# A change to a kernel

A Trainium2 kernel in raw Bass. Each change is traced through the code before it is run; then its result is given, and at the end why.

## The inputs

From the reference program:

~~~python
kernel_name = 'mk_flamingo_gated_d2_seqx_r2_3e72f8'
~~~

The reference program's inputs, by name, type and shape:

~~~text
x: float32 [2, 2048, 512]
ctx_1024: float32 [2, 154, 512]
mask_BxSxS2_ik0: int32 [2, 2048, 154]
g_xattn: float32 [2]
g_ffn: float32 [2]
L0_xattn_wq_w: float32 [512, 512]
L0_xattn_wk_w: float32 [512, 512]
L0_xattn_wv_w: float32 [512, 512]
L0_xattn_dense_w: float32 [512, 512]
L0_xattn_wq_b: float32 [512]
L0_xattn_wk_b: float32 [512]
L0_xattn_wv_b: float32 [512]
L0_xattn_dense_b: float32 [512]
L0_ffn_W1: float32 [512, 2048]
L0_ffn_b1: float32 [2048]
L0_ffn_W2: float32 [2048, 512]
L0_ffn_b2: float32 [512]
L1_xattn_Wq: float32 [512, 512]
L1_xattn_bq: float32 [512]
L1_xattn_Wk: float32 [512, 512]
L1_xattn_bk: float32 [512]
L1_xattn_Wv: float32 [512, 512]
L1_xattn_bv: float32 [512]
L1_xattn_qn_scale: float32 [512]
L1_xattn_qn_bias: float32 [512]
L1_xattn_kn_scale: float32 [512]
L1_xattn_kn_bias: float32 [512]
L1_xattn_vn_scale: float32 [512]
L1_xattn_vn_bias: float32 [512]
L1_xattn_Wo: float32 [512, 512]
L1_xattn_bo: float32 [512]
L1_ffn_w1: float32 [512, 2048]
L1_ffn_b1: float32 [2048]
L1_ffn_w2: float32 [2048, 512]
L1_ffn_b2: float32 [512]
~~~

## The kernel

This version passes the check below. Parts that the changes do not touch are left out, as marked.

~~~python
import concourse.bass as bass
from concourse import mybir
from concourse.alu_op_type import AluOpType as ALU
from contextlib import ExitStack
from dataclasses import dataclass
import numpy as np
DT = mybir.dt
F32, F32R, BF16, F16, I32 = DT.float32, DT.float32r, DT.bfloat16, DT.float16, DT.int32
ACT = mybir.ActivationFunctionType
AX = mybir.AxisListType
B, S, D = 2, 2048, 512
KEYS, HEADS, DH = 154, 16, 32
INNER = 2048
P = 128
KT = D // P
MT = INNER // P
GH = P // DH
CHUNK = 512
QT = CHUNK // P
CPB = S // CHUNK
NCH = B * CPB
TAIL = KEYS - P
SLOT = 32
KPAD = P + SLOT
# ... lines 25 to 39 left out
class Keys:
# ... lines 41 to 46 left out
    v_tail: object
# ... lines 48 to 75 left out
def context_phase(nc, pre, w, ident, norm, wq, wd, keys):
    with ExitStack() as ctx:
# ... lines 78 to 108 left out
        rows = [slice(DH * j, DH * (j + 1)) for j in range(GH)]
        @block.sync
        def _(sp):
# ... lines 112 to 121 left out
            if norm:
# ... lines 123 to 126 left out
        small = 96 if norm else 32
        @block.scalar
        def _(act):
# ... lines 130 to 132 left out
            if norm:
                act.wait_ge(small_loaded, small)
            for b in range(B):
                for t in range(KT):
                    act.wait_ge(kT_done, b * KT + t // 2 * 2 + 2)
                    src = ps[:, 2 * b + t // 2, (t % 2) * 256:(t % 2) * 256 + KPAD]
                    if norm:
# ... lines 140 to 145 left out
            for b in range(B):
                act.wait_ge(k_scaled, b + 1)
                nc.scalar.activation(keys.hi[:, b, :, :], k_all[:, b, :, :], ACT.Copy).then_inc(k_hi, 1)
                act.wait_ge(k_hi, b + 1)
                for j in range(GH):
                    nc.scalar.activation(keys.bd[rows[j], b, :, j, :], k_all[rows[j], b, :, 0:KEYS],
                                         ACT.Copy).then_inc(bd_done, 1)
                    nc.scalar.activation(keys.tail_hi[rows[j], b, :, j, :],
                                         k_all[rows[j], b, :, P:KPAD], ACT.Copy).then_inc(bd_done, 1)
        @block.gpsimd
        def _(pool):
            nc.gpsimd.memset(keys.tail_hi[:, :, :, :, :].bitcast(F32), 0.0).then_inc(zeroed, 1)
            nc.gpsimd.memset(keys.tail_lo[:, :, :, :, :].bitcast(F32), 0.0).then_inc(zeroed, 1)
            nc.gpsimd.memset(keys.v_tail[:, :, :, :], 0.0).then_inc(zeroed, 1)
            nc.gpsimd.memset(keys.bd[:, :, :, :, :].bitcast(F32), 0.0).then_inc(zeroed, 1)
            if norm:
# ... lines 162 to 171 left out
        def _(dve):
# ... lines 173 to 177 left out
            for u in range(8):
# ... lines 179 to 181 left out
                if norm:
# ... lines 183 to 186 left out
            if norm:
# ... lines 188 to 200 left out
            for b in range(B):
                if norm:
# ... lines 203 to 205 left out
                nc.vector.tensor_copy(keys.v_main[:, b, :], nat[:, 4 + 2 * b, :]).then_inc(v_placed, 1)
                for j in range(GH):
                    v = nat[rows[j], 5 + 2 * b, :].rearrange("p (t g d) -> p t g d", t=KT, g=GH)
                    nc.vector.tensor_copy(keys.v_tail[rows[j], b, :, DH * j:DH * (j + 1)], v[:, :, j, :])\
                        .then_inc(v_placed, 1)
            for b in range(B):
                dve.wait_ge(k_shifted, KT * (b + 1))
                nc.vector.tensor_scalar(k_all[:, b, :, :], k_all[:, b, :, :], float(DH) ** -0.5, None,
                                        ALU.mult).then_inc(k_scaled, 1)
            for b in range(B):
                dve.wait_ge(k_hi, b + 1)
                nc.vector.tensor_tensor(keys.lo[:, b, :, :], k_all[:, b, :, :],
                                        keys.hi[:, b, :, :].bitcast(F32), ALU.subtract).then_inc(k_lo, 1)
                for j in range(GH):
                    dve.wait_ge(bd_done, 2 * GH * b + 2 * j + 2)
                    nc.vector.tensor_tensor(keys.tail_lo[rows[j], b, :, j, :],
                                            k_all[rows[j], b, :, P:KPAD],
                                            keys.tail_hi[rows[j], b, :, j, :].bitcast(F32),
                                            ALU.subtract).then_inc(k_lo, 1)
        @block.tensor
        def _(pe):
# ... lines 227 to 234 left out
            if norm:
# ... lines 236 to 245 left out
def attention_phase(nc, pre, w, ident, ident_bf, gate, norm, masked, wq, wd, keys, src, dst):
    with ExitStack() as ctx:
        n = Named(nc, ctx, pre + "att")
        pick = n.sb("pick", [P, 2 * KT, P], F32R)
        e_main = n.sb("e_main", [P, KT, DH])
        e_tail = n.sb("e_tail", [P, DH])
# ... lines 252 to 258 left out
        QB = 1 if norm else 2
        qT = [[n.sb(f"qT{i}_{x}", [P, KT, CHUNK], F32R) for x in ("hi", "lo")] for i in range(QB)]
        p_main = n.sb("p_main", [P, 2, GH, CHUNK])
        p_tail = n.sb("p_tail", [P, KT, CHUNK])
# ... lines 263 to 265 left out
        rs = n.sb("rs", [P, KT, QT, GH])
# ... lines 267 to 272 left out
        if norm:
# ... lines 274 to 283 left out
        bank = [n.ps(f"bank{i}", [P, 512]) for i in range(2)]
        score = n.ps("score", [P, GH, 512])
        values = n.ps("values", [P, 512])
# ... lines 287 to 291 left out
        x_stats, x_mv, x_eps, x_rstd, x_norm = (n.sem(s) for s in
                                                ("x_stats", "x_mv", "x_eps", "x_rstd", "x_norm"))
# ... lines 294 to 297 left out
        qT_ps, q_filled = n.sem("qT_ps"), n.sem("q_filled")
# ... lines 299 to 310 left out
        last = NCH - 1
        src_v = src.rearrange("(c q p) n -> c p q n", q=QT, p=P)
        dst_v = dst.rearrange("(c q p) n -> c p q n", q=QT, p=P)
        n_consts = 112 if norm else 96
        @block.sync
        def _(sp):
# ... lines 317 to 342 left out
            if norm:
# ... lines 344 to 350 left out
            for it in range(NCH):
                if it + 2 < NCH:
# ... lines 353 to 359 left out
            sp.wait_ge(stored, 16 * NCH)
        @block.gpsimd
        def _(pool):
# ... lines 363 to 383 left out
            def widen(it, ts):
                pool.wait_ge(recip_done, it + 1)
                for t in ts:
                    if KT * it + t >= RB:
                        pool.wait_ge(rT_ps, KT * it + t - RB + 1)
                    nc.gpsimd.tensor_copy(
                        r_wide[:, t % RB, :, :].rearrange("p q (j d) -> p (q j) d", j=GH),
                        rs[:, t, :, :].rearrange("p q j -> p (q j)").unsqueeze(2)
                        .broadcast_to([P, QT * GH, DH])).then_inc(widened, 1)
# ... lines 393 to 396 left out
            if norm:
# ... lines 398 to 400 left out
            for it in range(NCH):
# ... lines 402 to 404 left out
                if norm and it < last:
                    q_rstd_of(it + 1)
                if it + 2 < NCH:
                    x_rstd_of(it + 2)
                if it:
                    widen(it - 1, range(RB, KT))
            widen(last, range(KT))
            add_gate_bias(last)
        @block.scalar
        def _(act):
            act.wait_ge(consts_in, n_consts)
            for h in range(2):
                nc.scalar.activation(pick[:, h * KT:(h + 1) * KT, :],
                                     p_main[:, 0, h, :].rearrange("p (t c) -> p t c", c=P), ACT.Copy)\
                    .then_inc(pick_done, 1)
            act.wait_ge(pick_done, 2)
            def xT_front(it, ks):
                for k in ks:
                    act.wait_ge(xT_ps, KT * it + k + 1)
                    nc.scalar.activation(xT[0][:, k, :], bank[k % 2][:, :], ACT.Copy)\
                        .then_inc(xT_hi, 1)
            def q_front(it, ts):
                for t in ts:
# ... lines 428 to 435 stand in the diff
                    nc.scalar.activation(q_full[:, t % 2, :], bank[t % 2][:, :], ACT.Identity,
                                         scale=q_col[:, 0, t:t + 1], bias=q_col[:, 1, t:t + 1])\
                        .then_inc(q_filled, 1)
                    act.wait_ge(q_filled, KT * it + t + 1)
                    nc.scalar.activation(qT[0][0][:, t, :], q_full[:, t % 2, :], ACT.Copy)\
                        .then_inc(q_hi, 1)
            def neg_front(it):
                act.wait_ge(neg_ps, it + 1)
                nc.scalar.activation(negT[:, :], sums[:, :], ACT.Copy, scale=-1.0)\
                    .then_inc(neg_done, 1)
            def exps_tail(it):
                for t in range(KT):
                    act.wait_ge(score_ps, NS * it + t + 1)
                    if it:
                        act.wait_ge(p_used, KT * (it - 1) + t + 1)
                    nc.scalar.activation(p_tail[:, t, :], score[:, t, :], ACT.Exp).then_inc(exp_done, 1)
            def exps_main(it, t):
                if KT * it + t >= 2:
                    act.wait_ge(p_used, KT * it + t - 1)
                for j in range(GH):
                    act.wait_ge(score_ps, NS * it + KT + GH * t + j + 1)
                    nc.scalar.activation(p_main[:, t % 2, j, :], score[:, j, :], ACT.Exp)\
                        .then_inc(exp_done, 1)
            def c_evict(it, t):
                act.wait_ge(c_ps, KT * it + t + 1)
                if it >= 2:
                    act.wait_ge(cT_lo, KT * (it - 2) + t + 1)
                nc.scalar.activation(c_sb[:, it % 2, t, :], values[:, :], ACT.Copy).then_inc(c_out, 1)
            def s_evict(it):
                act.wait_ge(p_used, KT * it + KT)
                if it:
                    act.wait_ge(sT_ps, it)
                nc.scalar.activation(s_sb[:, :], sums[:, :], ACT.Copy).then_inc(s_out, 1)
            def cT_back(it, ts):
                for t in ts:
                    act.wait_ge(c_normed, KT * it + t + 1)
                    nc.scalar.activation(cT[0][:, t, :], c_sb[:, it % 2, t, :], ACT.Copy)\
# ... lines 473 to 479 stand in the diff
                more = it < last
                if more:
                    xT_front(it + 1, (0, 1))
                neg_front(it)
# ... lines 484 to 492 stand in the diff
                    q_front(it + 1, (2, 3))
                exps_main(it, 2)
                c_evict(it, 1)
# ... lines 496 to 507 stand in the diff
        def _(dve):
            def norm_stats(it):
                dve.wait_ge(x_loaded, 16 * it + 16)
                for q in range(QT):
                    nc.vector.bn_stats(stats[:, q, :], x_in[:, q, :]).then_inc(x_stats, 1)
                dve.wait_ge(x_stats, QT * it + QT)
                nc.vector.memset(hold[:, :], 0.0)
                for q in range(QT):
                    nc.vector.bn_aggr(mv[:, q, :], stats[:, q, :]).then_inc(x_mv, 1)
            def norm_apply(it):
                dve.wait_ge(x_rstd, it + 1)
                for q in range(QT):
                    nc.vector.tensor_scalar(x_in[:, q, :], x_in[:, q, :], mv[:, q, 0:1],
                                            rstd[:, q:q + 1], ALU.subtract, ALU.mult)\
                        .then_inc(x_norm, 1)
            def mask_front(it):
                dve.wait_ge(mask_loaded, 32 * it + 32)
                if it:
# ... lines 526 to 533 left out
            def xT_front(it):
                for k in range(KT):
                    dve.wait_ge(xT_hi, KT * it + k + 1)
                    nc.vector.tensor_tensor(xT[1][:, k, :], bank[k % 2][:, :],
                                            xT[0][:, k, :].bitcast(F32), ALU.subtract)\
                        .then_inc(xT_lo, 1)
            def q_front(it, ts):
                for t in ts:
                    hi, lo = qT[it % QB]
                    dve.wait_ge(q_hi, KT * it + t + 1)
                    nc.vector.scalar_tensor_tensor(lo[:, t, :], bank[t % 2][:, :],
                                                   q_col[:, 1, t:t + 1],
                                                   hi[:, t, :].bitcast(F32), ALU.add,
                                                   ALU.subtract).then_inc(q_lo, 1)
            def q_rows_front(it, qs):
                for q in qs:
                    dve.wait_ge(q_ps, QT * it + q + 1)
                    nc.vector.tensor_tensor(qn[:, q, :], bank[q % 2][:, :], q_rows[:, :], ALU.add)\
                        .then_inc(q_row, 1)
                    dve.wait_ge(q_row, QT * it + q + 1)
                    nc.vector.bn_stats(q_stats[:, q, :], qn[:, q, :]).then_inc(q_st, 1)
            def q_norm_stats(it):
                dve.wait_ge(q_st, QT * it + QT)
                nc.vector.memset(hold[:, :], 0.0)
                for q in range(QT):
                    nc.vector.bn_aggr(q_mv[:, q, :], q_stats[:, q, :]).then_inc(q_agg, 1)
            def q_norm_apply(it):
                dve.wait_ge(q_rs, it + 1)
                for q in range(QT):
# ... lines 563 to 570 stand in the diff
                        .then_inc(q_lo, 1)
            def max_of(it, m):
                t, q = m // QT, m % QT
                dve.wait_ge(max_ps, NM * it + m + 1)
                heads = score[:, 2 * (m % 2):2 * (m % 2) + 2, 0:2 * KEYS]\
                    .rearrange("p a (h k) -> p a h k", h=2)
                to = maxes[:, q, :].rearrange("p (j c) -> p j c", c=DH)[:, :, t]
                nc.vector.tensor_reduce(to, heads, AX.X, ALU.max).then_inc(max_done, 1)
            def c_back(it, ts):
                for t in ts:
                    u = KT * it + t
                    c = c_sb[:, it % 2, t, :]
                    dve.wait_ge(rT_ps, u + 1)
                    nc.vector.tensor_tensor(c, c, bank[t % 2][:, :], ALU.mult).then_inc(c_normed, 1)
                    if t != ts[0]:
                        lo_of(it, t - 1)
                lo_of(it, ts[-1])
            def lo_of(it, t):
# ... lines 589 to 596 left out
            def y_back(it, q):
                if q == 0:
                    dve.wait_ge(xg_done, it + 1)
                dve.wait_ge(y_ps, QT * it + q + 1)
                nc.vector.scalar_tensor_tensor(xg[:, q, :], bank[q % 2][:, :], gate, xg[:, q, :],
                                               ALU.mult, ALU.add).then_inc(y_done, 1)
            dve.wait_ge(zeroed, 4)
            norm_stats(0)
            norm_apply(0)
            dve.wait_ge(consts_in, n_consts)
            xT_front(0)
            if norm:
                q_rows_front(0, range(QT))
                q_norm_stats(0)
                q_norm_apply(0)
            else:
                q_front(0, range(KT))
            norm_stats(1)
            if masked:
# ... lines 616 to 622 stand in the diff
                max_of(0, m)
            for it in range(NCH):
                more, ahead = it < last, it + 2 < NCH
                if more:
                    xT_front(it + 1)
                if it:
                    recip_of(it - 1)
                if more:
                    for half in ((0, 1), (2, 3)):
                        if norm:
                            q_rows_front(it + 1, half)
                        else:
                            q_front(it + 1, half)
                        if ahead and not norm and half[0] == 0:
                            norm_stats(it + 2)
                    if norm:
                        q_norm_stats(it + 1)
                if ahead and norm:
                    norm_stats(it + 2)
                if more and norm:
# ... lines 643 to 665 stand in the diff
            for q in range(QT):
                y_back(last, q)
        @block.tensor
# ... lines 669 to 676 stand in the diff
                    elif it >= 3:
                        pe.wait_ge(y_done, QT * (it - 3) + 3 + k)
                    elif it:
                        pe.wait_ge(q_free, KT * (it - 1) + 3 + k)
                    for q in range(QT):
                        done = nc.tensor.transpose(bank[k % 2][:, q * P:(q + 1) * P],
                                                   x_in[:, q, k * P:(k + 1) * P], ident[:, :])
                    done.then_inc(xT_ps, 1)
            def q_front(it, ts):
                pe.wait_ge(xT_lo, KT * it + KT)
                for t in ts:
                    if t >= 2:
                        pe.wait_ge(q_row if norm else q_lo, KT * it + t - 1)
                    for k in range(KT):
                        if norm:
                            lhs = [x[:, k, t * P:(t + 1) * P] for x in xT]
                            rhs = [x[:, k * D:(k + 1) * D] for x in wq]
                        else:
                            lhs = [x[:, k * D + t * P:k * D + (t + 1) * P] for x in wq]
# ... lines 696 to 707 stand in the diff
                                                   qn[:, q, t * P:(t + 1) * P], ident[:, :])
                    done.then_inc(qT_ps, 1)
            def max_of(it, m):
                t, q, b = m // QT, m % QT, it // CPB
                if m == 0 and masked:
                    pe.wait_ge(mask_done, it + 1)
                if q == 0:
                    pe.wait_ge(q_hi, KT * it + t + 1)
                if m >= 2:
                    pe.wait_ge(max_done, NM * it + m - 1)
                elif it:
                    pe.wait_ge(exp_done, NS * it)
                for a in range(2):
                    to = score[:, 2 * (m % 2) + a, 0:2 * KEYS].rearrange("p (h k) -> p h k", h=2)
                    if masked:
                        nc.tensor.matmul(to, ident_bf[:, :], mask_add[:, q, :].unsqueeze(1)
                                         .broadcast_to([P, 2, KEYS]), start=True, stop=False)
                    done = nc.tensor.matmul(to, qT[it % QB][0][:, t, q * P:(q + 1) * P],
                                            keys.bd[:, b, t, 2 * a:2 * a + 2, :],
# ... lines 727 to 735 left out
            def scores_tail(it):
# ... lines 737 to 741 left out
                for t in range(KT):
# ... lines 743 to 745 left out
                    kt = [x[:, b, t].rearrange("p j k -> p (j k)") for x in (keys.tail_hi, keys.tail_lo)]
# ... lines 747 to 752 left out
            def scores_main(it, t):
                b = it // CPB
                rows = [slice(DH * j, DH * (j + 1)) for j in range(GH)]
                q2 = qT[it % QB]
                k2 = (keys.hi, keys.lo)
                if masked:
                    for j in range(GH):
                        pe.wait_ge(exp_done, NS * it + GH * t + j + 1)
                        nc.tensor.matmul(score[:, j, :], ident_bf[:, :], maskT_add[:, 0, :],
                                         start=True, stop=False)
                for i, (a, c) in enumerate(((0, 0), (0, 1), (1, 0))):
                    for j in range(GH):
                        if i == 0 and not masked:
                            pe.wait_ge(exp_done, NS * it + GH * t + j + 1)
                        nc.tensor.matmul(score[:, j, :], k2[a][rows[j], b, t, 0:P], q2[c][rows[j], t, :],
                                         start=i == 0 and not masked, stop=False)
                for j in range(GH):
                    nc.tensor.matmul(score[:, j, :], pick[rows[j], t, :], negT[rows[j], :],
                                     start=False, stop=True).then_inc(score_ps, 1)
            def values_of(it, t):
                b = it // CPB
                for part in range(3):
                    values_part(it, b, t, part)
            def values_part(it, b, t, part):
                if part == 0:
# ... lines 778 to 785 stand in the diff
                        done = nc.tensor.matmul(values[DH * j:DH * (j + 1), :],
                                                keys.v_main[:, b, DH * head:DH * (head + 1)],
                                                p_main[:, t % 2, j, :], start=False, stop=True,
                                                skip_group_check=True)
                    done.then_inc(c_ps, 1)
                if part == 2:
                    if t == 0 and it:
                        pe.wait_ge(recip_done, it)
                    for j in range(GH):
                        done = nc.tensor.matmul(sums[DH * j:DH * (j + 1), :], e_main[:, t, :],
                                                p_main[:, t % 2, j, :], start=t == 0,
                                                stop=t == KT - 1, skip_group_check=True)
                    if t == 0:
                        for g in range(KT):
                            done = nc.tensor.matmul(sums[DH * g:DH * (g + 1), :], e_tail[:, :],
                                                    p_tail[:, g, :], start=False, stop=False,
                                                    skip_group_check=True)
                    done.then_inc(p_used, 1)
            def sums_front(it):
                pe.wait_ge(s_out, it + 1)
                if it < last:
                    pe.wait_ge(neg_done, it + 2)
                for q in range(QT):
                    done = nc.tensor.matmul(sums[:, q * HEADS:(q + 1) * HEADS],
                                            s_sb[:, q * P:(q + 1) * P], gather[:, :],
                                            start=True, stop=True)
                done.then_inc(sT_ps, 1)
            def recips(it, ts):
                for t in ts:
                    pe.wait_ge(widened, KT * it + t + 1)
                    if t < 2 and it + 2 < NCH:
                        pe.wait_ge(q_row if norm else q_lo, KT * (it + 2) + t + 3)
# ... lines 818 to 824 stand in the diff
                        done = nc.tensor.transpose(bank[t % 2][:, q * P:(q + 1) * P],
                                                   r_wide[:, t % RB, q, :],
                                                   ident[:, :])
                    done.then_inc(rT_ps, 1)
            def y_back(it, i):
                q, k = i // KT, i % KT
                if i == 0:
                    pe.wait_ge(cT_lo, KT * it + KT)
                if k == 0 and q >= 2:
                    pe.wait_ge(y_done, QT * it + q - 1)
                done = hi_lo_matmul(nc, bank[q % 2][:, :], [x[:, k, q * P:(q + 1) * P] for x in cT],
                                    [x[:, k * D:(k + 1) * D] for x in wd], k == 0, k == KT - 1)
                if k == KT - 1:
                    done.then_inc(y_ps, 1)
            pe.wait_ge(pick_done, 2)
# ... lines 840 to 862 stand in the diff
                    q_front(it + 1, (2, 3))
                scores_main(it, 2)
                values_of(it, 1)
# ... lines 866 to 874 stand in the diff
                    if more:
# ... lines 876 to 881 stand in the diff
                    y_back(it - 1, 14)
                    y_back(it - 1, 15)
            sums_front(last)
            recips(last, range(KT))
            for i in range(KT * QT):
                y_back(last, i)
def ffn_phase(nc, pre, w, ident, gate, quantised, src, dst):
    with ExitStack() as ctx:
        n = Named(nc, ctx, pre + "ffn")
        w1 = [n.sb(f"w1_{x}", [P, MT, KT * P], F32R) for x in ("hi", "lo")]
        w2 = [n.sb(f"w2_{x}", [P, MT, D], F32R) for x in ("hi", "lo")]
        stage = n.sb("stage", [P, 2, D])
        x_in = n.sb("x_in", [P, QT, D])
        xg = n.sb("xg", [P, QT, D])
        xT = [n.sb(f"xT_{x}", [P, KT, CHUNK], F32R) for x in ("hi", "lo")]
        LAG, HB, AB = 3, 4, 3
        h = [n.sb(f"h_{x}", [P, HB, CHUNK], F32R) for x in ("hi", "lo")]
        b1 = n.sb("b1", [P, MT])
# ... lines 900 to 917 left out
        x_stats, x_mv, x_eps, x_rstd, x_norm = (n.sem(s) for s in
                                                ("x_stats", "x_mv", "x_eps", "x_rstd", "x_norm"))
# ... lines 920 to 927 left out
        last = NCH - 1
# ... lines 929 to 933 left out
        def _(sp):
# ... lines 935 to 958 left out
            for m in range(1, MT):
                weights(m)
                if m == MT // 2:
                    load(1)
            for it in range(NCH):
                if it + 2 < NCH:
# ... lines 965 to 968 left out
            sp.wait_ge(stored, 16 * NCH)
        @block.gpsimd
        def _(pool):
# ... lines 972 to 1010 left out
            for it in range(NCH):
                if it and not quantised:
                    residual(it)
                for m in range(MT):
                    if it == 0 and m + 1 < MT:
                        weights_lo(m + 1)
                    if quantised:
                        slope_of(MT * it + m)
# ... lines 1019 to 1021 left out
        def _(act):
# ... lines 1023 to 1025 left out
            def xT_front(it, ks):
                if it:
                    act.wait_ge(h_ps, MT * it)
                for k in ks:
                    act.wait_ge(xT_ps, KT * it + k + 1)
                    nc.scalar.activation(xT[0][:, k, :], tr[k % 2][:, :], ACT.Copy)\
                        .then_inc(xT_hi, 1)
            def relu_hi(u):
# ... lines 1034 to 1036 left out
                nc.scalar.activation(full[:, u % 2, :], hid[u % 2][:, :], ACT.Relu,
                                     bias=b1[:, u % MT:u % MT + 1]).then_inc(h_full, 1)
# ... lines 1039 to 1073 left out
            xT_front(0, range(KT))
            for it in range(NCH):
                for m in range(MT):
                    u = MT * it + m
                    turn = m == MT - 1 and it < last
                    if it == 0 and m + 1 < MT:
                        weights_hi(m + 1)
                    if turn:
                        xT_front(it + 1, (0, 1))
# ... lines 1083 to 1086 left out
                    if turn:
                        xT_front(it + 1, (2, 3))
                    if quantised and u:
                        rounded_hi(u - 1)
            if quantised:
                rounded_hi(MT * NCH - 1)
        @block.vector
        def _(dve):
# ... lines 1095 to 1106 left out
            def norm_apply(it):
                dve.wait_ge(x_rstd, it + 1)
                for q in range(QT):
                    nc.vector.tensor_scalar(x_in[:, q, :], x_in[:, q, :], mv[:, q, 0:1],
                                            rstd[:, q:q + 1], ALU.subtract, ALU.mult)\
                        .then_inc(x_norm, 1)
            def xT_front(it, ks):
                for k in ks:
                    dve.wait_ge(xT_hi, KT * it + k + 1)
                    nc.vector.tensor_tensor(xT[1][:, k, :], tr[k % 2][:, :],
                                            xT[0][:, k, :].bitcast(F32), ALU.subtract)\
                        .then_inc(xT_lo, 1)
# ... lines 1119 to 1123 left out
            def round_hidden(u):
# ... lines 1125 to 1127 left out
                nc.vector.tensor_scalar(full[:, u % 2, :], hid[u % 2][:, :],
                                        b1[:, u % MT:u % MT + 1], ROUND_IN, ALU.add, ALU.add)\
                    .then_inc(h_full, 1)
            def gelu(u):
                s = u % 2
                dve.wait_ge(gridded, u + 1)
                nc.vector.scalar_tensor_tensor(full[:, s, :], grid[:, s, :], ROUND_256 - ROUND_4,
                                               full[:, s, :], ALU.add, ALU.subtract)\
                    .then_inc(dist, 1)
                dve.wait_ge(dist, u + 1)
                dve.wait_ge(slope, u + 1)
                nc.vector.scalar_tensor_tensor(at_next[:, s, :], full[:, s, :], HALF_STEP,
                                               at_next[:, s, :], ALU.add, ALU.mult)\
                    .then_inc(lerp, 1)
                dve.wait_ge(lerp, u + 1)
                nc.vector.scalar_tensor_tensor(at_grid[:, u % AB, :], at_next[:, s, :], -4.0,
                                               at_grid[:, u % AB, :], ALU.mult, ALU.add)\
                    .then_inc(added, 1)
            def rounded_lo(u):
                dve.wait_ge(h_hi, u + 1)
                nc.vector.scalar_tensor_tensor(h[1][:, u % HB, :], at_grid[:, u % AB, :], -ROUND_256,
                                               h[0][:, u % HB, :].bitcast(F32), ALU.add,
                                               ALU.subtract).then_inc(h_lo, 1)
            def y_plain(it):
                dve.wait_ge(xg_done, it + 1)
                dve.wait_ge(h_used, MT * it + MT)
# ... lines 1154 to 1156 left out
            def y_add_bias(it):
                dve.wait_ge(h_used, MT * it + MT)
                if it:
                    dve.wait_ge(y_done, QT * it)
                for q in range(QT):
                    nc.vector.tensor_tensor(y_at[q], acc[q][:, :], out_bias[:, :], ALU.add)\
                        .then_inc(y_bias, 1)
            def y_rounded(it, q):
                dve.wait_ge(y_bias, QT * it + q + 1)
                nc.vector.tensor_scalar(y_at[q], y_at[q], ROUND_256, ROUND_256, ALU.add,
                                        ALU.subtract).then_inc(y_round, 1)
                dve.wait_ge(y_round, QT * it + q + 1)
                if q == 0:
                    dve.wait_ge(xg_loaded, 16 * it + 16)
                nc.vector.scalar_tensor_tensor(xg[:, q, :], y_at[q], gate, xg[:, q, :],
                                               ALU.mult, ALU.add).then_inc(y_done, 1)
            norm_stats(0)
            norm_apply(0)
            xT_front(0, range(KT))
            for it in range(NCH):
                for m in range(MT):
# ... lines 1178 to 1194 stand in the diff
                            y_rounded(it - 1, m - 2)
                    else:
                        if turn:
                            xT_front(it + 1, (0, 1))
                        relu_lo(u)
                        if turn:
                            xT_front(it + 1, (2, 3))
                        if it and m == 1:
                            y_plain(it - 1)
                    if it < last:
                        if m == 7:
                            norm_stats(it + 1)
# ... lines 1207 to 1214 stand in the diff
                    y_rounded(last, q)
            else:
                y_plain(last)
        @block.tensor
        def _(pe):
            def xT_front(it, ks):
                pe.wait_ge(x_norm, QT * it + QT)
                for k in ks:
                    if k >= 2:
                        pe.wait_ge(xT_lo, KT * it + k - 1)
                    elif it:
                        pe.wait_ge(xT_lo, KT * it + k - 1)
                    for q in range(QT):
                        done = nc.tensor.transpose(tr[k % 2][:, q * P:(q + 1) * P],
                                                   x_in[:, q, k * P:(k + 1) * P], ident[:, :])
                    done.then_inc(xT_ps, 1)
            def first_product(it, m):
                u = MT * it + m
# ... lines 1233 to 1243 left out
            def second_product(it, m):
                u = MT * it + m
                pe.wait_ge(h_lo, u + 1)
                for q in range(QT):
                    if m == 0 and it:
                        pe.wait_ge(y_bias if quantised else y_done, QT * (it - 1) + q + 1)
                    done = hi_lo_matmul(nc, acc[q][:, :],
                                        [x[:, u % HB, q * P:(q + 1) * P] for x in h],
                                        [x[:, m, :] for x in w2], m == 0, m == MT - 1)
                done.then_inc(h_used, 1)
            xT_front(0, range(KT))
            for it in range(NCH):
                for m in range(MT):
# ... lines 1257 to 1259 left out
                    elif it and m < 2:
                        second_product(it - 1, MT - 2 + m)
                    if m == MT - 2 and it < last:
                        xT_front(it + 1, (0, 1))
                if it < last:
                    xT_front(it + 1, (2, 3))
                second_product(it, MT - 3)
            second_product(last, MT - 2)
            second_product(last, MT - 1)
def flamingo_kernel(nc, d, out):
    with ExitStack() as ctx:
# ... lines 1271 to 1276 left out
        for layer in range(2):
# ... lines 1278 to 1280 left out
            norm = layer == 1
            with ExitStack() as att:
                asb = lambda name, shape, dt: att.enter_context(nc.sbuf_tensor(pre + name, shape, dt))
                wq = [asb(f"wq_{x}", [P, KT * D], F32R) for x in ("hi", "lo")]
                wd = [asb(f"wd_{x}", [P, KT * D], F32R) for x in ("hi", "lo")]
                keys = Keys(asb("k_hi", [P, B, KT, KPAD], F32R), asb("k_lo", [P, B, KT, KPAD], F32R),
                            asb("k_bd", [P, B, KT, GH, KEYS], F32R),
                            asb("k_tail_hi", [P, B, KT, GH, SLOT], F32R),
                            asb("k_tail_lo", [P, B, KT, GH, SLOT], F32R),
                            asb("v_main", [P, B, D], F32), asb("v_tail", [P, B, KT, P], F32))
                context_phase(nc, pre, w, ident, norm, wq, wd, keys)
                attention_phase(nc, pre, w, ident, ident_bf, gates[:, layer:layer + 1], norm,
                                layer == 1, wq, wd, keys, stream, streams[layer])
# ... lines 1294 to 1297 left out
def kernel(**inputs):
# ... lines 1299 to 1309 left out
    for j in range(GH):
# ... lines 1311 to 1313 left out
    d["mask"] = np.ascontiguousarray(m.reshape(NCH, QT, P, KEYS))
    mt = m.reshape(NCH, CHUNK, KEYS).transpose(0, 2, 1)
    maskT = np.zeros((NCH, P, 2, CHUNK), m.dtype)
    maskT[:, :, 0] = mt[:, :P]
    for j in range(GH):
# ... lines 1319 to 1321 left out
    e_main = np.zeros((P, KT, DH), f32)
    e_tail = np.zeros((P, DH), f32)
    gather = np.zeros((P, HEADS), f32)
    for t in range(KT):
        e_main[:, t, t] = 1.0
        for j in range(GH):
            own = slice(DH * j, DH * (j + 1))
            pick[DH * j + t, t, :] = 1.0
            pick[DH * j + t, KT + t, own] = 1.0
            pick[ONES_COL, KT + t, DH * j + TAIL:DH * (j + 1)] = -BIG
            gather[DH * j + t, GH * t + j] = 1.0
            gather[DH * t + KT + j, GH * t + j] = 1.0
    for j in range(GH):
        e_tail[DH * j:DH * (j + 1), KT + j] = 1.0
# ... lines 1336 to 1363 left out
~~~

## The check

Each version is built for the chip and then run in the instruction-level simulator with its race detector on. The run must end, and the outputs must be finite and agree with the reference within bounds. A version can fail by a data race, a semaphore race, a deadlock, NaN or inf, wrong values, a read of memory that it has not written, or a refusal by the build. The simulator fills memory that was never written with NaN and refuses most reads of bytes that still belong to an earlier tile.

## Change 1, to the kernel above

~~~diff
--- before.py
+++ after.py
@@ -428,8 +428,8 @@
                     act.wait_ge(q_ps, KT * it + t + 1)
                     nc.scalar.activation(qT[it % QB][0][:, t, :], bank[t % 2][:, :], ACT.Identity,
                                          bias=q_col[:, 1, t:t + 1]).then_inc(q_hi, 1)
-            def q_front_norm(it):
-                for t in range(KT):
+            def q_front_norm(it, ts):
+                for t in ts:
                     act.wait_ge(qT_ps, KT * it + t + 1)
                     if KT * it + t >= 2:
                         act.wait_ge(q_lo, KT * it + t - 1)
@@ -473,7 +473,7 @@
                         .then_inc(cT_hi, 1)
             xT_front(0, range(KT))
             if norm:
-                q_front_norm(0)
+                q_front_norm(0, range(KT))
             else:
                 q_front(0, range(KT))
             for it in range(NCH):
@@ -484,9 +484,11 @@
                 if more:
                     xT_front(it + 1, (2, 3))
                 exps_tail(it)
+                if more and not norm:
+                    q_front(it + 1, (0,))
                 exps_main(it, 0)
                 if more and not norm:
-                    q_front(it + 1, (0, 1))
+                    q_front(it + 1, (1,))
                 exps_main(it, 1)
                 c_evict(it, 0)
                 if more and not norm:
@@ -496,12 +498,14 @@
                 exps_main(it, 3)
                 if it:
                     cT_back(it - 1, (0, 1))
+                if more and norm:
+                    q_front_norm(it + 1, (0, 1))
                 c_evict(it, 2)
-                if more and norm:
-                    q_front_norm(it + 1)
                 if it:
                     cT_back(it - 1, (2, 3))
                 c_evict(it, 3)
+                if more and norm:
+                    q_front_norm(it + 1, (2, 3))
                 s_evict(it)
             cT_back(last, range(KT))
         @block.vector
@@ -563,8 +567,8 @@
                     nc.vector.tensor_scalar(qn[:, q, :], qn[:, q, :], q_mv[:, q, 0:1],
                                             q_rstd[:, q:q + 1], ALU.subtract, ALU.mult)\
                         .then_inc(q_norm, 1)
-            def qT_front(it):
-                for t in range(KT):
+            def qT_front(it, ts):
+                for t in ts:
                     dve.wait_ge(q_hi, KT * it + t + 1)
                     nc.vector.tensor_tensor(qT[0][1][:, t, :], q_full[:, t % 2, :],
                                             qT[0][0][:, t, :].bitcast(F32), ALU.subtract)\
@@ -616,7 +620,7 @@
                 mask_front(0)
                 maskT_front(0)
             if norm:
-                qT_front(0)
+                qT_front(0, range(KT))
             norm_apply(1)
             dve.wait_ge(ones_set, 1)
             for m in range(NM):
@@ -643,23 +647,26 @@
                     q_norm_apply(it + 1)
                 if more and masked:
                     mask_front(it + 1)
-                if ahead:
+                if ahead and not norm:
                     norm_apply(it + 2)
                 if it:
                     c_back(it - 1, (0, 1))
+                if ahead and norm:
+                    norm_apply(it + 2)
                 if more and norm:
-                    qT_front(it + 1)
+                    qT_front(it + 1, (0, 1))
                 if it:
                     c_back(it - 1, (2, 3))
                 for m in range(NM):
                     if more:
                         max_of(it + 1, m)
+                    if m == 1 and more and norm:
+                        qT_front(it + 1, (2, 3))
                     if m == 3 and more and masked:
                         maskT_front(it + 1)
-                    if it and m in (7, 11):
-                        y_back(it - 1, m // 4 - 1)
-                if it:
-                    y_back(it - 1, 2)
+                    if it and m in (7, 11, 14):
+                        y_back(it - 1, (m - 6) // 4)
+                if it:
                     y_back(it - 1, 3)
             recip_of(last)
             c_back(last, range(KT))
@@ -669,8 +676,7 @@
         def _(pe):
             q_free = q_filled if norm else q_lo
             def xT_front(it, ks):
-                if ks[0] == 0:
-                    pe.wait_ge(x_norm, QT * it + QT)
+                pe.wait_ge(x_norm, QT * it + QT)
                 for k in ks:
                     if k >= 2:
                         pe.wait_ge(xT_lo, KT * it + k - 1)
@@ -696,12 +702,12 @@
                             rhs = [x[:, k, :] for x in xT]
                         done = hi_lo_matmul(nc, bank[t % 2][:, :], lhs, rhs, k == 0, k == KT - 1)
                     done.then_inc(q_ps, 1)
-            def qT_front(it):
+            def qT_front(it, ts):
                 pe.wait_ge(q_norm, QT * it + QT)
-                for t in range(KT):
+                for t in ts:
                     if t >= 2:
                         pe.wait_ge(q_filled, KT * it + t - 1)
-                    elif it >= 2:
+                    if it >= 2:
                         pe.wait_ge(c_normed, KT * (it - 2) + t + 1)
                     for q in range(QT):
                         done = nc.tensor.transpose(bank[t % 2][:, q * P:(q + 1) * P],
@@ -778,8 +784,10 @@
                     pe.wait_ge(exp_done, NS * it + KT + GH * (t + 1))
                     if KT * it + t:
                         pe.wait_ge(c_out, KT * it + t)
-                    nc.tensor.matmul(values[:, :], keys.v_tail[:, b, t, :], p_tail[:, t, :],
-                                     start=True, stop=False, skip_group_check=True)
+                    for j in range(GH):
+                        own = slice(DH * j, DH * (j + 1))
+                        nc.tensor.matmul(values[own, :], keys.v_tail[:, b, t, own], p_tail[:, t, :],
+                                         start=True, stop=False, skip_group_check=True)
                 if part == 1:
                     for j in range(GH):
                         head = GH * t + j
@@ -818,7 +826,7 @@
                     elif t < 2 and it:
                         pe.wait_ge(y_done, QT * (it - 1) + 3 + t)
                     elif norm and it + 2 < NCH:
-                        pe.wait_ge(q_filled, KT * (it + 2) + t + 1)
+                        pe.wait_ge(q_filled, KT * (it + 2) + t - 1)
                     else:
                         pe.wait_ge(c_normed, KT * it + t - 1)
                     for q in range(QT):
@@ -840,23 +848,27 @@
             xT_front(0, range(KT))
             q_front(0, range(KT))
             if norm:
-                qT_front(0)
+                qT_front(0, range(KT))
             for m in range(NM):
                 max_of(0, m)
             for it in range(NCH):
                 more = it < last
                 if more:
-                    xT_front(it + 1, (0, 1))
+                    xT_front(it + 1, (0,))
                 neg_front(it)
+                if more:
+                    xT_front(it + 1, (1,))
                 scores_tail(it)
                 if more:
                     xT_front(it + 1, (2, 3))
                 scores_tail_max(it)
-                scores_main(it, 0)
                 if it:
                     sums_front(it - 1)
                 if more:
-                    q_front(it + 1, (0, 1))
+                    q_front(it + 1, (0,))
+                scores_main(it, 0)
+                if more:
+                    q_front(it + 1, (1,))
                 scores_main(it, 1)
                 values_of(it, 0)
                 if more:
@@ -866,9 +878,9 @@
                 scores_main(it, 3)
                 if it:
                     recips(it - 1, (0, 1))
+                if more and norm:
+                    qT_front(it + 1, (0, 1))
                 values_of(it, 2)
-                if more and norm:
-                    qT_front(it + 1)
                 if it:
                     recips(it - 1, (2, 3))
                 for m in range(NM):
@@ -876,6 +888,8 @@
                         max_of(it + 1, m)
                     if m == 1:
                         values_of(it, 3)
+                        if more and norm:
+                            qT_front(it + 1, (2, 3))
                     if it and m >= 2:
                         y_back(it - 1, m - 2)
                 if it:
@@ -1178,17 +1192,18 @@
                     u = MT * it + m
                     turn = m == MT - 1 and it < last
                     if quantised:
+                        if it and m == 0:
+                            gelu(u - 1)
+                            rounded_lo(u - 2)
                         round_hidden(u)
+                        if u >= 2 and not (it and m == 0):
+                            rounded_lo(u - 2)
                         if turn:
-                            rounded_lo(u - 2)
                             xT_front(it + 1, (0, 1))
-                        if u:
+                        if u and not (it and m == 0):
                             gelu(u - 1)
                         if turn:
                             xT_front(it + 1, (2, 3))
-                            rounded_lo(u - 1)
-                        elif u >= 2 and not (it and m == 0):
-                            rounded_lo(u - 2)
                         if it and m == 1:
                             y_add_bias(it - 1)
                         if it and 2 <= m < 2 + QT:
@@ -1207,8 +1222,8 @@
                         if m == 10:
                             norm_apply(it + 1)
             if quantised:
+                rounded_lo(MT * NCH - 2)
                 gelu(MT * NCH - 1)
-                rounded_lo(MT * NCH - 2)
                 rounded_lo(MT * NCH - 1)
                 y_add_bias(last)
                 for q in range(QT):
~~~

### Trace

**Step 1, the hunks.**
- ACT `q_front_norm(it, ts)`: now takes a list of t. Reads `bank[t%2]`; touches `q_full`, `qT[0][0]`, `q_filled`, `q_hi`.
- ACT prologue: `range(KT)`. ACT loop: plain `q_front` is split around `exps_main(it,0)`; the norm halves go before `c_evict(it,2)` and after `c_evict(it,3)`.
- DVE `qT_front(it, ts)`: halves, `q_lo`. `norm_apply(it+2)` is later for norm. The second half is at m==1. `y_back` runs at m = 7, 11, 14.
- PE `xT_front`: waits `x_norm` always. `qT_front(it, ts)`: `elif` becomes `if` for `c_normed`.
- PE tail values: four 32-column matmuls into `values`.
- PE `recips`: the `q_filled` count falls from t+1 to t-1.
- PE loop: `xT_front` is split, `sums_front` is earlier, `q_front` is split, `qT_front` halves go before `values_of(it,2)` and after `values_of(it,3)` at m==1.
- FFN DVE: `gelu` and `rounded_lo` are reordered for the quantised layer.

Constants: KT = QT = GH = 4, NCH = 8. From the loops, NM = 16 and NS = 20.

**Step 2, split tail values.** Does the narrower stationary lose terms? `v_tail` is zeroed, then filled only at `v_tail[rows[j], b, :, DH*j:DH*(j+1)]`, so it is block diagonal. Slice `own` keeps all 128 contraction rows and gives output partitions 32j to 32j+31. Each `start=True` clears the written bits of its own quadrant only, as the Trainium skill says on its PSUM page. The four clears cover the four quadrants, and part 1 then adds with `start=False`. The sum is the same. The output starts 0/32/64/96 are legal.

**Step 3, single-buffered qT.** With norm, QB = 1. ACT writes `qT[0][0]` for it+1 after `exps_main(it,3)`, whose last wait is `score_ps >= NS*it+20`. PE matmuls complete in program order, so every score read of iteration `it` has finished. DVE writes the low part only after `q_hi`. That closes the overwrite.

**Step 4, first half of qT on the banks.** Take it=1. `recips(0,(0,1))` writes banks 0 and 1. `qT_front(2,(0,1))` waits `c_normed >= 1` and then 2, which is DVE having read them. At it=0, `qT_front(1,(0,1))` has no such wait, but `q_norm >= 8` follows all of `q_row`, the readers of those banks. Next, `recips(0,(2,3))` waits `q_filled >= KT*2+t-1`, i.e. 9 for t=2 and 10 for t=3: ACT has read qT tiles 0 and 1 from banks 0 and 1. The lower count matches the new order. At it=7 the `else` branch waits `c_normed >= 25` and 26, which also fits.

**Step 5, second half of qT, entering.** `qT_front(2,(2,3))` runs at m==1 of it=1. For t=2 it waits `q_filled >= 9` and `c_normed >= 3`; for t=3, 10 and 4. DVE has therefore consumed `recips(0,2)` in bank 0 and `recips(0,3)` in bank 1. The change to `if` is needed here, and it is present.

**Step 6, second half of qT, leaving.** Who uses banks 0 and 1 next on PE? In the same loop, `if it and m >= 2: y_back(it - 1, m - 2)`. At m=2 of it=1 this is `y_back(0, 0)`: q=0, k=0, writing `bank[0]` with the start flag. Which wait holds it until ACT has read tile 2 from `bank[0]`? That read is `activation(q_full[:, 0, :], bank[0], ...)`, giving `q_filled` 11.
- `y_back` waits for `if i == 0: pe.wait_ge(cT_lo, KT * it + KT)`, i.e. `cT_lo >= 4`. DVE raises that in `c_back(0,(2,3))`, before its max loop.
- `if k == 0 and q >= 2` does not apply.
- `max_of(2, 2)` before it has q=2, so no `q_hi` wait, and m>=2 gives `max_done >= 33`, i.e. only `max_of(2,0)` on DVE. DVE issues `max_of(2,0)` and `max_of(2,1)` before its `qT_front(2,(2,3))`, so 33 says nothing about `q_hi` 11.
- `qT_front(2,3)` itself waits only up to `q_filled >= 10`.

Before the change, all four qT tiles came ahead of `recips(it-1,(2,3))`, whose waits `q_filled >= KT*(it+2)+t+1` covered this read. Nothing replaces them on the way to `y_back`.

**Step 7, can ACT order save it?** ACT reaches tile 2 after `cT_back(0,(2,3))` and `c_evict(1,3)`, and must wait `qT_ps >= 11`, which the transpose into `bank[0]` raises. After that transpose PE runs tile 3's four transposes, `max_of(2,2)`, then the write of bank 0. No semaphore joins ACT's read to that write. It is also the same bank and the same quadrants, for which the Trainium skill names a collision error when two engines access them at once. At m=3, `y_back(0,1)` repeats the unguarded write. By m=4 the wait `max_done >= 35` implies DVE's later qT work, which is too late for the first writes; bank 1, at m=6, is covered by it. The same pattern recurs for it = 1 to 6. Lines 727 to 735, the end of `max_of` and what follows it, are unseen; the verdict rests on the printed waits.

**Step 8, cycles.** Does the new order deadlock? PE `values_of(it,3)` waits `c_out >= 4it+3` from `c_evict(it,2)`, which ACT issues after `q_front_norm` (0,1); those need only `qT_ps` from the earlier half. ACT's second half needs `c_ps` of tile 3, which PE issues before the second qT half, then `q_lo >= 4(it+1)+1`, given by DVE's first half. DVE's second half needs `q_hi` of tile 2 only, after its `max_of` 0 and 1. PE `y_back` i=8 at m=10 waits for `y_done` q=0, issued at DVE m=7; i=12 at m=14 waits for q=1 from m=11. DVE's q=2 at m=14 needs i=11, issued at PE m=13. No cycle.

**Step 9, sums and x.** `sums_front(it-1)` waits `neg_done >= it+1`, satisfied by ACT's `neg_front(it)`; `values_of(it,0)` still waits `recip_done >= it`. PE's split `q_front` halves match ACT's order. `norm_apply(it+2)` precedes the next iteration's `x_norm` wait.

**Step 10, FFN.** At u=15 DVE does `round_hidden(15)`, `rounded_lo(13)`, the xT halves and `gelu(14)`. PE's `second_product(it,13)` needs `h_lo >= 14`, supplied. At u=16 come `gelu(15)`, `rounded_lo(14)`, `round_hidden(16)`; at u=17, `rounded_lo(15)`. Order and counts are kept. The tail runs 126, then 127. The gpsimd side is not shown.

**Step 11, weighing.** Only one fault stands: in the norm layer at it=1, m=2, PE overwrites `bank[0]` while ACT's read of qT tile 2 is unordered against it. It is absent from the dependency graph on every schedule, so the race detector should report it before any comparison of values. The forecast is a data race on PSUM.

Verdict before the run: it fails with a data race (chance of passing: 5 in 100).

### Result

The version failed with a data race.

~~~text
PsumBankConflict: PSUM bank conflict (core 0): Activation READ(l1_att_bank0) and the earlier PE WRITE(l1_att_bank0) both use PSUM bank 0, partitions 0-31, and nothing orders them: the earlier instruction is PE instruction #6539 and engine Activation is only synchronized with PE instructions through #6528.
Prior Instruction I-13549 :  PE Matmult out=[dt.float32@l1_att_bank0_set:[[512, 128], [1, 512]]] in=[dt.float32r@l1_wd_hi_set:[[2048, 128], [1, 512]], dt.float32r@l1_att_xT_lo_set:[[2048, 128], [1, 128]]] start_tensor_calc=False stop_tensor_calc=False tile_size=(128, 128) tile_position=(0, 0) 
Current Instruction I-11090 : ACT Activation wait:S[l1_att_q_lo]>=9 out=[dt.float32@l1_att_q_full_set:[[1024, 128], [1, 512]]] in=[dt.float32@l1_att_bank0_set:[[512, 128], [1, 512]], dt.float32@l1_att_q_col_set+6:[[8, 128], [1, 1]], dt.float32@l1_att_q_col_set+2:[[8, 128], [1, 1]], 0] func=ActivationFunctionType.Identity  update:S[l1_att_q_filled]++1
~~~

## Trying a fix

Step 6 found this fault. I-11090 waits `l1_att_q_lo >= 9`, so it is ACT's tile 2 read of `bank[0]` for iteration 2; I-13549 is a product of `y_back(0, ...)`. PE #6539 lies beyond #6528, ACT's synchronized point. The repair needs `q_filled` 11 before bank 0 and 12 before bank 1.

~~~diff
--- before.py
+++ after.py
@@ -839,4 +839,6 @@
                 if i == 0:
                     pe.wait_ge(cT_lo, KT * it + KT)
+                if norm and it + 2 < NCH and k == 0 and q < 2:
+                    pe.wait_ge(q_filled, KT * (it + 2) + 3 + q)
                 if k == 0 and q >= 2:
                     pe.wait_ge(y_done, QT * it + q - 1)
~~~

`y_back(0, 0)` now waits for 11 and `y_back(0, 4)` for 12, so ACT has read each bank first. The largest count, 32, is reached. No cycle appears: ACT's second half needs tile 3's `c_ps`, both `qT_ps` increments and DVE's first-half `q_lo`, all issued earlier. Entry to `xT_front(2, ...)` already waits for `q_filled` 7 and 8. A hidden fault in the left-out lines or the reordered FFN remains the main risk. Chance of passing: 88 in 100.

The patched version passed the check.

The run confirms that the added `q_filled` wait orders the reported pair, and no second fault shows; the patched version was not run on a chip. The patch cures the fault and keeps the change's order of calls.

The cause overstates "12 before bank 1": `max_of(2, 4)` already waits for `max_done` 35, which implies that read. So the wait for 12 adds no order, and only the one for 11 is needed.

## Why change 1 failed

The deciding rule is the message's: two engines using one PSUM bank and quadrant must be ordered. The passing kernel issued all four qT tiles before `recips(it - 1, (2, 3))`, whose `q_filled` waits, 11 and 12 at it=1, protected `y_back`.

A chip could be harmed (not run): the overwrite gives ACT wrong data, and simultaneous access raises `PSUM_COLLISION` by the Trainium skill's PSUM page.

The trace in hindsight. The forecast of a data race on PSUM was right, by the real cause. Step 6 decided it, and its counts 33, 11 and 10 hold, as does the finding in step 7 that bank 1 is covered.

Step 8 is false in "DVE's second half needs `q_hi` of tile 2 only": the loop over (2, 3) also waits for tile 3, so for `q_hi` 11 and 12 at it=1. It is also false in "those need only `qT_ps` from the earlier half": ACT's `q_front_norm(it + 1, (0, 1))` also waits for `q_lo`, 7 and 8 at it=1, which DVE's second half of the iteration before gives. The no-cycle finding survives, because that half comes an iteration earlier and because ACT produces tiles 2 and 3 without needing the DVE half that waits for them.

The patched version's pass bears out steps 2, 8 (in its finding) and 9 for the simulator, and the FFN reordering of step 10, whose gpsimd side was left out; no run tested these hunks alone. The verdict allowed for the unseen end of `max_of`; the message confirms that nothing there orders the pair.

To carry over. When a producer into a shared PSUM bank is moved past an instruction whose wait covered its reader, find the next writer of that bank in the new order and check that it waits for that reader's count, directly or through another engine's.
